# A change to a kernel

A Trainium2 kernel in raw Bass. Each change is traced through the code before it is run; then its result is given, and at the end why.

## The inputs

From the reference program:

~~~python
kernel_name = 'mk_seq_preln_d1_jaxref_r8_f7b0b5'
_drawn_inputs = setup_inputs
def setup_inputs(seed: int=0):
    np.random.seed(seed)
    _w = jnp.asarray
    def _L0_attn_setup():
        import jax, jax.numpy as jnp
        import numpy as np
        import math
        DIM, NHEAD, WINDOW = (128, 16, 128)
        DK = DIM // NHEAD
        key = jax.random.key(seed)
        k1, k2, k3 = jax.random.split(key, 3)
        x = jax.random.normal(k1, (4, 256, DIM), dtype=jnp.float32)
        w_qkv = jax.random.normal(k2, (3 * DIM, DIM), dtype=jnp.float32) * (1.0 / math.sqrt(DIM))
        w_proj = jax.random.normal(k3, (DIM, DIM), dtype=jnp.float32) * (1.0 / math.sqrt(DIM))
        return {'x': x, 'w_qkv': w_qkv, 'w_proj': w_proj}
    _L0_attn_in = _L0_attn_setup()
    def _L0_ffn_setup():
        import jax, jax.numpy as jnp
        import numpy as np
        TOPK = 8
        BN_EPS = 1e-05
        key = jax.random.key(seed)
        ks = jax.random.split(key, 5)
        b, n, d = (2, 128, 128)
        h, nk, kd = (8, 32, 128)
        ne = nk * nk
        scale = 0.02
        return {'inputs': jax.random.normal(ks[0], (b, n, d), jnp.float32), 'gamma': jnp.ones((d,), jnp.float32), 'beta': jnp.zeros((d,), jnp.float32), 'w_q': jax.random.normal(ks[1], (2 * h * kd, d), jnp.float32) * scale, 'keys': jax.random.normal(ks[2], (h, nk, 2, kd), jnp.float32) * scale, 'key_in': jax.random.normal(ks[3], (ne, d), jnp.float32) * scale, 'key_out': jax.random.normal(ks[4], (ne, d), jnp.float32) * scale}
    _L0_ffn_in = _L0_ffn_setup()
    _d = {'L0_attn_x': _L0_attn_in['x'], 'L0_attn_w_qkv': _L0_attn_in['w_qkv'], 'L0_attn_w_proj': _L0_attn_in['w_proj'], 'L0_ffn_gamma': _L0_ffn_in['gamma'], 'L0_ffn_beta': _L0_ffn_in['beta'], 'L0_ffn_w_q': _L0_ffn_in['w_q'], 'L0_ffn_keys': _L0_ffn_in['keys'], 'L0_ffn_key_in': _L0_ffn_in['key_in'], 'L0_ffn_key_out': _L0_ffn_in['key_out']}
    _x0 = _d['L0_attn_x']
    _d['L0_attn_x'] = jax.random.normal(jax.random.fold_in(jax.random.key(seed), 1), (16, 512, 128), dtype=_x0.dtype)
    del _x0
    return _d
def setup_inputs(seed=0):
    import zlib
    import numpy as np
    out = dict(_drawn_inputs(seed))
    spreads = {'L0_ffn_gamma': (1.0, 0.6), 'L0_ffn_beta': (0.0, 0.8)}
    factors = {'L0_ffn_w_q': 8.0, 'L0_ffn_keys': 8.0, 'L0_ffn_key_in': 8.0, 'L0_ffn_key_out': 8.0}
    for name, (base, spread) in spreads.items():
        noise = np.random.default_rng([zlib.crc32(name.encode()), seed]).standard_normal(out[name].shape)
        drawn = base * np.exp(spread * noise) if base else spread * noise
        out[name] = jnp.asarray(drawn.astype(out[name].dtype))
    for name, factor in factors.items():
        out[name] = (out[name] * factor).astype(out[name].dtype)
    return out
~~~

## The kernel

This version passes the check below. Parts that the changes do not touch are left out, as marked.

~~~python
from contextlib import ExitStack
import numpy as np
import concourse.bass as bass
from concourse import mybir
F32 = mybir.dt.float32
BF16 = mybir.dt.bfloat16
ACT = mybir.ActivationFunctionType
ALU = mybir.AluOpType
AX = mybir.AxisListType
P = 128
SEQS = 16
T = 512
TILES = T // P
# ... lines 14 to 28 stand in the diff
        return ctx.enter_context(nc.sbuf_tensor(name, shape, dt))
    def ps(name, shape, dt=F32):
        return ctx.enter_context(nc.psum_tensor(name, shape, dt))
    def sem(name):
        return ctx.enter_context(nc.semaphore(name))
    xs = x.rearrange("(s i p) c -> s p i c", i=TILES, p=P)
    x1s = x1_out.rearrange("(s i p) c -> s p i c", i=TILES, p=P)
    x2Ts = x2T_out.rearrange("c (s n) -> s c n", n=T)
    q_parts = nc.dram_tensor("q_parts", (3, P, T), BF16, kind="Internal").ap()
    k_parts = nc.dram_tensor("k_parts", (3, P, T), BF16, kind="Internal").ap()
    m_parts = nc.dram_tensor("m_parts", (3, H, T), BF16, kind="Internal").ap()
    wq = sb("wq", [P, 3 * P])
# ... lines 41 to 48 stand in the diff
    mv = sb("mv", [P, TILES, 2])
    ve = sb("ve", [P, TILES])
    half = sb("half", [P, TILES])
    rs = sb("rs", [P, TILES])
    xn = sb("xn", [P, TILES, P])
    xnT = [sb(f"xnT{b}", [P, T]) for b in range(2)]
    qp = sb("qp", [P, 3, T], BF16)
    kp = sb("kp", [P, 3, T], BF16)
    rq = sb("rq", [P, T])
    rk = sb("rk", [P, T])
    Q = [sb(f"Q{b}", [P, H, T], BF16) for b in range(2)]
    K = [sb(f"K{b}", [P, H, T], BF16) for b in range(2)]
    V = [sb(f"V{b}", [P, 2 * VSUB + SLOT_V]) for b in range(2)]
    mx = sb("mx", [P, H, TILES])
    mp = sb("mp", [HT, 3, P], BF16)
    rm = sb("rm", [HT, P])
    PT = sb("PT", [P, 8, SLOT_PT])
    U = [sb(f"U{b}", [P, 2, T]) for b in range(2)]
    rec = sb("rec", [P, 2, 2 * H])
    A = sb("A", [P, TILES, P])
    AT = sb("AT", [P, T])
    X1 = sb("X1", [P, TILES, P])
    t6 = sb("t6", [P, TILES, 6])
    tv = sb("tv", [P, TILES, 2])
    te = sb("te", [P, TILES])
    trs = sb("trs", [P, TILES])
    X2 = sb("X2", [P, TILES, P])
    X2T = sb("X2T", [P, T])
    SX = ps("SX", [P, 2, 256])
    SY = ps("SY", [P, 2, 512])
    TX = ps("TX", [P, 2, 256])
    TY = ps("TY", [P, 2, 512])
    PV = ps("PV", [P, T])
    MB = ps("MB", [P, TILES, P])
    names = ("waits_passed max_parts_stored memory_loaded keys_merged keys_copied consts_loaded "
             "v_pads_set k_ones_set x_variance x_rstd x_loaded xn_ready xn_turned xnT_ready q_product "
             "q_part1 q_rest q_part2 q_part3 k_product k_part1 k_rest k_part2 k_part3 v_product "
             "v_ready q_stored k_stored heads_0_7_loaded heads_8_15_loaded outer_scores inner_scores "
             "outer_maxima inner_maxima outer_scoresT inner_scoresT outer_exp inner_exp exp_masked "
             "values_product values_copied maxima_turned max_part1 max_rest max_part2 max_part3 "
             "max_rows_loaded att_turned att_normed attT_product attT_copied projected x1_ready "
             "x1_variance x1_rstd x2_ready x2_turned x2T_ready bn_stats_ready residual_loaded "
# ... lines 91 to 105 stand in the diff
    def bank_free(pe, name, t, c):
        at = ORDER.index(name)
        for back in range(1, len(SHARED) + 1):
            j, dt = (at - back) % len(SHARED), -1 if back > at else 0
            _, _, off, sname, per, nth = SHARED[j]
            if 0 <= c + dt + off < SEQS:
                pe.wait_ge(S[sname], (t + dt + off) * per + nth)
                return
    def await_(eng, semaphore, count):
        eng.wait_ge(semaphore, count)
        eng.sem_inc(S["waits_passed"], 1)
    def v_slots(b):
        x = VSUB + SLOT_V // 2
        return V[b][:, 0:2 * x].rearrange("p (s x) -> p s x", s=2)[:, :, 0:VSUB].rearrange("p s (m w) -> p s m w", w=SLOT_V)
    block = ctx.enter_context(nc.Block())
# ... lines 121 to 127 stand in the diff
        sp.wait_ge(S["x_loaded"], 16)
        sp.dma_start(xin[1][:, :, :], xs[1]).then_inc(S["x_loaded"], 16)
        sp.wait_ge(S["x_loaded"], 32)
        for dst, src in [(WQF[:, :, :], w_q.rearrange("(g k) d -> k g d", k=P)), (KT[:, :], keysT)] + extra[1:]:
            sp.dma_start(dst, src).then_inc(S["memory_loaded"], 16)
# ... lines 133 to 150 stand in the diff
                    await_(sp, S["x1_ready"], t - 2)
                sp.dma_start(xres[:, :, :], xs[t - 2]).then_inc(S["residual_loaded"], 16)
            if 0 <= c - 1 < SEQS:
                await_(sp, S["max_part3"], (t - 1) * 2 + 2)
                shift_rows(t - 1, 1, (c - 1) % 2)
# ... lines 156 to 163 stand in the diff
                await_(sp, S["q_stored"], 16 * (t + 2))
                await_(sp, S["k_stored"], 16 * (t + 2))
                if c - 1 >= 0:
                    await_(sp, S["inner_scoresT"], (t - 1) * H + 8)
                if c >= 0 and c + 2 < SEQS:
                    sp.dma_start(xin[c % 2][:, :, :], xs[t + 2]).then_inc(S["x_loaded"], 16)
                if c <= 0:
                    sp.wait_ge(S["k_ones_set"], c + 2)
                back(t + 1, 0, (c + 1) % 2)
            if 0 <= c < SEQS:
                await_(sp, S["max_part3"], t * 2 + 1)
                shift_rows(t, 0, c % 2)
            if 0 <= c - 2 < SEQS:
                if c == SEQS + 1:
                    x1_first, x2T_first = first
                    sp.wait_ge(S["x1_stored"], 16)
# ... lines 180 to 182 left out
                await_(sp, S["x1_ready"], t - 1)
                sp.dma_start(x1s[t - 2], X1[:, :, :]).then_inc(S["x1_stored"], 16)
                await_(sp, S["x2T_ready"], t - 1)
                sp.dma_start(x2Ts[t - 2], X2T[:, :]).then_inc(S["x2T_stored"], 16)
            if 0 <= c + 1 < SEQS:
                if c - 1 >= 0:
                    await_(sp, S["inner_scoresT"], (t - 1) * H + 16)
                back(t + 1, 1, (c + 1) % 2)
        steps(sp, step)
        await_(sp, S["first_loaded"], 32)
        await_(sp, S["x1_stored"], 16 * SEQS)
        await_(sp, S["x2T_stored"], 16 * SEQS)
    @block.gpsimd
    def _(pool):
        nc.gpsimd.memset(half[:, :], -0.5).then_inc(S["v_pads_set"], 1)
        for b in range(2):
            nc.gpsimd.memset(V[b][:, :], 0.0).then_inc(S["v_pads_set"], 1)
        pool.wait_ge(S["v_pads_set"], 3)
        for b in range(2):
            nc.gpsimd.memset(v_slots(b)[:, :, :, DK:DK + 1], 1.0).then_inc(S["v_pads_set"], 1)
# ... lines 203 to 206 left out
        def step(t, c):
            for h in range(H):
# ... lines 209 to 211 left out
                if 0 <= c - 1 < SEQS:
                    pt = PT[:, h % 8, :]
                    y = pt[:, 512:1280].rearrange("p (j n) -> p j n", j=2)
                    await_(pool, S["outer_exp"], (t - 1) * H + h + 1)
                    mask(pt[:, 128:256], False, False).then_inc(S["exp_masked"], 1)
                    mask(pt[:, 256:384], False, True).then_inc(S["exp_masked"], 1)
# ... lines 218 to 224 stand in the diff
    @block.scalar
    def _(act):
        act.wait_ge(S["v_pads_set"], 5)
# ... lines 228 to 237 stand in the diff
                        act.wait_ge(S["v_product"], t)
                    nc.scalar.copy(xnT[1 - b][:, :].rearrange("p (i n) -> p i n", n=P), MB[:, :, :]).then_inc(S["xnT_ready"], 1)
                for hh, nm, src, dst, r, sc in ((5, "q", MB, qp, rq, DK ** -0.5), (7, "k", MB, kp, rk, 1.0)):
                    if h == hh and 0 <= c + 1 < SEQS:
                        act.wait_ge(S[nm + "_product"], t + 2)
                        if c >= 0:
                            act.wait_ge(S[nm + "_stored"], 16 * (t + 1))
                        nc.scalar.mul(dst[:, 0, :].rearrange("p (i n) -> p i n", n=P), src[:, :, :], sc).then_inc(S[nm + "_part1"], 1)
                    if h == hh + 1 and 0 <= c + 1 < SEQS:
                        act.wait_ge(S[nm + "_rest"], t + 2)
                        nc.scalar.copy(dst[:, 1, :], r[:, :]).then_inc(S[nm + "_part2"], 1)
                if h == 8 and c == -1:
                    act.wait_ge(S["keys_merged"], 1)
                    nc.scalar.copy(KM[:, :], MB[:, :, :].rearrange("p i n -> p (i n)")).then_inc(S["keys_copied"], 1)
                if h == 13 and 0 <= c < SEQS:
                    act.wait_ge(S["v_product"], t + 1)
                    if c >= 2:
# ... lines 255 to 261 stand in the diff
                        nc.scalar.copy(U[(c - ds_) % 2][:, g // 2, :], PV[:, :]).then_inc(S["values_copied"], 1)
                if h == 11 and 0 <= c - 2 < SEQS:
                    act.wait_ge(S["attT_product"], t - 1)
                    nc.scalar.copy(AT[:, :].rearrange("p (i n) -> p i n", n=P), MB[:, :, :]).then_inc(S["attT_copied"], 1)
                if h == 15 and 0 <= c - 2 < SEQS:
                    act.wait_ge(S["x2_turned"], t - 1)
                    if c - 2 >= 1:
# ... lines 269 to 291 stand in the diff
    @block.vector
    def _(dve):
        def stats(part, s, src, a6, av, ae, s1, s2, to):
            if part == 0:
                for i in range(TILES):
                    nc.vector.bn_stats(a6[:, i, :], src[:, i, :]).then_inc(s1, 1)
                return
            await_(dve, s1, (s + 1) * TILES)
            for i in range(TILES):
                nc.vector.bn_aggr(av[:, i, :], a6[:, i, :]).then_inc(s2, 1)
            dve.wait_ge(s2, (s + 1) * TILES)
            nc.vector.tensor_scalar(ae[:, :], av[:, :, 1], EPS, None, ALU.add).then_inc(to, 1)
        def norm(src, av, r, dst, to):
# ... lines 305 to 316 stand in the diff
                if 0 <= c < SEQS:
                    n = t * H + h + 1
                    dve.wait_ge(S["outer_scores"], n)
                    if h == 0 and c >= 1:
                        dve.wait_ge(S["maxima_turned"], t * 2 - 1)
# ... lines 322 to 333 stand in the diff
                if h == 1 and 0 <= c + 1 < SEQS:
                    stats(1, t + 1, xin[1 - b], st6, mv, ve, S["x_stats"], S["x_means"], S["x_variance"])
                if h == 3 and 0 <= c + 1 < SEQS:
                    dve.wait_ge(S["x_rstd"], t + 2)
                    if c >= 0:
# ... lines 339 to 448 stand in the diff
                    pe.transpose(MB[0:HT, 0, :], mx[:, 8:16, :].rearrange("p h i -> p (h i)"), idf[:, :]).then_inc(S["maxima_turned"], 1)
                if h == 9 and 0 <= c < SEQS:
                    bank_free(pe, "mt0", t, c)
                    pe.wait_ge(S["inner_maxima"], t * H + 8)
                    pe.transpose(MB[0:HT, 0, :], mx[:, 0:8, :].rearrange("p h i -> p (h i)"), idf[:, :]).then_inc(S["maxima_turned"], 1)
                if h == 4 and 0 <= c + 1 < SEQS:
                    bank_free(pe, "xnT", t, c)
                    pe.wait_ge(S["xn_ready"], t + 2)
                    for i in range(TILES):
                        o = pe.transpose(MB[:, i, :], xn[:, i, :], idf[:, :])
                    o.then_inc(S["xn_turned"], 1)
                if h == 5 and 0 <= c + 1 < SEQS:
                    bank_free(pe, "q", t, c)
                    pe.wait_ge(S["xnT_ready"], t + 2)
                    pe.matmul(MB[:, :, :], wq[:, 0:P], xnT[1 - b][:, :], start=True, stop=True).then_inc(S["q_product"], 1)
                if h == 7 and 0 <= c + 1 < SEQS:
                    bank_free(pe, "k", t, c)
                    pe.matmul(MB[:, :, :], wq[:, P:2 * P], xnT[1 - b][:, :], start=True, stop=True).then_inc(S["k_product"], 1)
                if h == 8 and c == -1:
                    pe.wait_ge(S["memory_loaded"], 16 * (2 + len(extra) - 1))
                    pe.wait_ge(S["k_rest"], 1)
# ... lines 470 to 480 left out
                for i, sl in enumerate(ASLOT):
                    if h == sl and 0 <= c - 2 < SEQS:
# ... lines 483 to 487 left out
                        o.then_inc(S["att_turned"], 1)
                if h == 11 and 0 <= c - 2 < SEQS:
                    bank_free(pe, "at", t, c)
                    for i in range(TILES):
                        o = pe.transpose(MB[:, i, :], A[:, i, :], idf[:, :])
                    o.then_inc(S["attT_product"], 1)
                if h == 12 and 0 <= c - 2 < SEQS:
                    bank_free(pe, "pj", t, c)
                    for i in range(TILES):
                        o = pe.matmul(MB[:, i, :], AT[:, i * P:(i + 1) * P], wp[:, :], start=True, stop=True)
                    o.then_inc(S["projected"], 1)
                if h == 15 and 0 <= c - 2 < SEQS:
                    bank_free(pe, "x2T", t, c)
                    pe.wait_ge(S["x2_ready"], t - 1)
                    for i in range(TILES):
# ... lines 503 to 512 stand in the diff
GN = GT * P
FH = 8
NK = 32
NE = NK * NK
BLK = NE // P
TOPK = 8
# ... lines 519 to 526 left out
def ffn(nc, ctx, x1, x2T, KM, key_in, key_out, gb, ident, bnst, first, out):
    def sb(name, shape, dt=F32):
        return ctx.enter_context(nc.sbuf_tensor(name, shape, dt))
    def ps(name, shape, dt=F32):
        return ctx.enter_context(nc.psum_tensor(name, shape, dt))
    def sem(name):
        return ctx.enter_context(nc.semaphore(name))
# ... lines 534 to 541 left out
    X2T = [first[1], sb("X2T1", [P, GN])]
    X1 = [first[0], sb("X11", [P, GT, P])]
# ... lines 544 to 546 left out
    SIM = [sb(f"SIM{b}", [P, 2, FH, NK]) for b in range(4)]
# ... lines 548 to 559 left out
    MB = ps("MB2", [P, GN])
# ... lines 561 to 567 left out
    S = {n: sem("f_" + n) for n in names}
# ... lines 569 to 576 left out
    def wait_pos(eng, s, v):
        if not isinstance(v, int) or v > 0:
            eng.wait_ge(s, v)
    def await_(eng, semaphore, count):
        eng.wait_ge(semaphore, count)
        eng.sem_inc(S["waits_passed"], 1)
    block = ctx.enter_context(nc.Block())
    @block.sync
    def _(sp):
        sp.sem_inc(S["x2T_loaded"], 16)
        sp.sem_inc(S["x1_loaded"], 16)
        def group(g, b, more):
            real = not (isinstance(g, int) and g == 0)
            if more:
                await_(sp, S["x2T_loaded"], (g + 1) * 16)
                if real:
                    await_(sp, S["bn_rows"], g)
                    await_(sp, S["expert_copied"], g * BLK)
                sp.dma_start(X2T[1 - b][:, :], x2Tg[g + 1]).then_inc(S["x2T_loaded"], 16)
            if real:
                store(g - 1, 1 - b)
            if more:
                await_(sp, S["x1_loaded"], (g + 1) * 16)
                sp.dma_start(X1[1 - b][:, :, :], x1g[g + 1]).then_inc(S["x1_loaded"], 16)
        def store(g, b):
            await_(sp, S["out_copied"], (g + 1) * GT)
            sp.dma_start(outg[g], OUT[b][:, :, :]).then_inc(S["out_stored"], 16)
            await_(sp, S["out_stored"], (g + 1) * 16)
        steps(sp, group)
        store(GROUPS - 1, 1)
    def pair_sums(eng, j, h, q):
        sx = SIM[q][:, 0, h, :].unsqueeze(2).broadcast_to([P, NK, NK])
        sy = SIM[q][:, 1, h, :].unsqueeze(1).broadcast_to([P, NK, NK])
        return eng.tensor_tensor(SUM[(q * FH + h) % RING][:, :].rearrange("p (i j) -> p i j", i=NK), sx, sy, ALU.add)
    def sum_buffer_free(eng, j, h):
        wait_pos(eng, S["weights_masked"], j * FH + h - RING + 1)
    @block.gpsimd
    def _(pool):
# ... lines 615 to 627 left out
    def _(act):
        def sim_copy(j, q):
            act.wait_ge(S["sim_product"], j + 1)
            nc.scalar.copy(SIM[q][:, :, :, :].rearrange("p a h k -> p (a h k)"), MB[:, :]).then_inc(S["sim_copied"], 1)
# ... lines 632 to 636 left out
        def o_copy(g, b, e):
            act.wait_ge(S["expert_product"], g * BLK + e + 1)
            nc.scalar.copy(GE[b][:, e, :], MB[:, :]).then_inc(S["expert_copied"], 1)
        def bnt(g, b):
            act.wait_ge(S["x2T_loaded"], (g + 1) * 16)
            nc.scalar.activation(BNT[b][:, :], X2T[b][:, :], ACT.Identity, scale=ab[:, 0:1], bias=ab[:, 1:2]).then_inc(S["bn_rows"], 1)
# ... lines 643 to 702 left out
    def _(dve):
# ... lines 704 to 713 left out
        def choose(part, j, r, q):
            if part == 0:
                await_(dve, S["sim_copied"], j + 1)
            if part < 4:
                for e in range(4 * part, 4 * part + 4):
                    to = M8X[q] if e < FH else M8Y[q]
# ... lines 720 to 722 left out
            if part == 4:
# ... lines 724 to 730 left out
                nc.vector.tensor_tensor(CD[:, :, 16:20], x[:, :, 4:8], y[:, :, 0:1].broadcast_to([P, FH, 4]), ALU.add).then_inc(S["candidates"], 1)
            if part == 5:
                await_(dve, S["candidates"], j + 1)
# ... lines 734 to 737 left out
                nc.vector.tensor_tensor(D8[:, :, :], TOP[q][:, :, :], CD[:, :, 0:1].broadcast_to([P, FH, TOPK]), ALU.subtract).then_inc(S["top_less_max"], 1)
            if part == 6:
                dve.wait_ge(S["top_exp"], j + 1)
                nc.vector.tensor_reduce(Z[:, :], E8[:, :, :], AX.X, ALU.add).then_inc(S["exp_sum"], 1)
            if part == 7:
                dve.wait_ge(S["log_sum"], j + 1)
                nc.vector.scalar_tensor_tensor(out=NB[q][:, :], in0=LZ[:, :], scalar=-1.0, in1=TOP[q][:, :, 0], op0=ALU.mult, op1=ALU.subtract).then_inc(S["bias_ready"], 1)
        dve.wait_ge(S["x2T_loaded"], 16)
        nc.vector.tensor_scalar(BNT[0][:, :], X2T[0][:, :], ab[:, 0:1], ab[:, 1:2], ALU.mult, ALU.add).then_inc(S["bn_rows"], 1)
        for part in range(8):
            choose(part, 0, 0, 0)
        def experts(j, g, b, k):
# ... lines 750 to 752 left out
            nc.vector.tensor_tensor(CT[k % 2][:, :, :], WT[:, :, :], GE[b][:, :, k * P:(k + 1) * P], ALU.mult).then_inc(S["experts_weighted"], 1)
        def group(g, b, more):
            for k in range(GT):
# ... lines 756 to 759 left out
                for h in range(FH):
# ... lines 761 to 767 left out
                    nc.vector.scalar_tensor_tensor(out=W[h % WRING][:, :], in0=SUM[(k * FH + h) % RING][:, :], scalar=TOP[q][:, h, TOPK - 1:TOPK],
                                                   in1=E[h % 2][:, :], op0=ALU.is_ge, op1=ALU.mult).then_inc(S["weights_masked"], 1)
# ... lines 770 to 772 left out
    def _(pe):
        def similar(j, b, k):
            pe.matmul(MB[:, :], BNT[b][:, k * P:(k + 1) * P], KM[:, :], start=True, stop=True).then_inc(S["sim_product"], 1)
        def o_block(b, e):
            pe.matmul(MB[:, :], key_in[:, e * P:(e + 1) * P], X2T[b][:, :], start=True, stop=True).then_inc(S["expert_product"], 1)
# ... lines 778 to 830 left out
def program(nc, x, w_qkvT, w_projT, ident, identb, band, w_q, keysT, key_inT, key_out, gb, out):
    x1 = nc.dram_tensor("x1", (SEQS * T, P), F32, kind="Internal").ap()
    x2T = nc.dram_tensor("x2T", (P, SEQS * T), F32, kind="Internal").ap()
    with ExitStack() as both:
        def sb(name, shape):
            return both.enter_context(nc.sbuf_tensor(name, shape, F32))
# ... lines 837 to 841 left out
        bnst = sb("bnst", [P, SEQS, 6])
        first = [sb("X1_first", [P, TILES, P]), sb("X2T_first", [P, T])]
        extra = [(idf[:, :], ident), (KI[:, :], key_inT), (KO[:, :, :], key_out), (GB[:, :], gb)]
        with ExitStack() as ctx:
            attention(nc, ctx, x, w_qkvT, w_projT, identb, band, w_q, keysT, idf, bnst, KM, extra, x1, x2T, first)
        with ExitStack() as ctx:
            ffn(nc, ctx, x1, x2T, KM, KI, KO, GB, idf, bnst, first, out)
def kernel(L0_attn_x, L0_attn_w_qkv, L0_attn_w_proj, L0_ffn_gamma, L0_ffn_beta, L0_ffn_w_q, L0_ffn_keys,
           L0_ffn_key_in, L0_ffn_key_out):
    import ml_dtypes
    import numpy as np
    import concourse.bacc as bacc
    from concourse.bass_utils import run_bass_kernel_spmd
    w = np.asarray(L0_attn_w_qkv).reshape(3, P, P)
    dh = [w[n].reshape(H, DK, P).transpose(1, 0, 2).reshape(P, P) for n in range(2)]
# ... lines 857 to 869 stand in the diff
        "key_out": np.asarray(L0_ffn_key_out).reshape(BLK, P, P).transpose(1, 0, 2),
        "gb": np.stack([np.asarray(L0_ffn_gamma), np.asarray(L0_ffn_beta)], axis=1),
    }
    arrays = {name: np.ascontiguousarray(a) for name, a in arrays.items()}
    nc = bacc.Bacc("TRN2", target_bir_lowering=False, num_devices=1)
    args = {name: nc.dram_tensor("in_" + name, a.shape, mybir.dt.from_np(a.dtype), kind="ExternalInput").ap()
            for name, a in arrays.items()}
    out = nc.dram_tensor("out_0", (SEQS * T, P), F32, kind="ExternalOutput").ap()
    program(nc, out=out, **args)
    ran = run_bass_kernel_spmd(nc, [{"in_" + name: a for name, a in arrays.items()}], core_ids=[0])
    return ran.results[0]["out_0"].reshape(SEQS, T, P)
~~~

## The check

Each version is built for the chip and then run in the instruction-level simulator with its race detector on. The run must end, and the outputs must be finite and agree with the reference within bounds. A version can fail by a data race, a semaphore race, a deadlock, NaN or inf, wrong values, a read of memory that it has not written, or a refusal by the build. The simulator fills memory that was never written with NaN and refuses most reads of bytes that still belong to an earlier tile.

## Change 1, to the kernel above

~~~diff
--- before.py
+++ after.py
@@ -14,15 +14,17 @@
 H = 16
 DK = P // H
 EPS = 1e-5
-TERMS = 9
-KQ = TERMS * DK
+TERMS = ((0, 3), (1, 2), (2, 1))
+KQ = DK * sum(n for _, n in TERMS)
 SHIFT = 3
+HALF = P // 2
+LOADS = 16 * 2 * sum(1 + n for _, n in TERMS)
 HT = H // 2 * TILES
 TWO_ONES = float(np.array([0x3F803F80], np.uint32).view(np.float32)[0])
 SLOT_V = 32
 SLOT_PT = 1280
-VSLOT = ((6, 1), (10, 1), (14, 1), (2, 2))
-ASLOT = (3, 8)
+VSLOT = ((4, 1), (8, 1), (12, 1), (0, 2))
+ASLOT = (6, 8)
 VSUB = TILES * H // 2 * SLOT_V
 def attention(nc, ctx, x, w_qkvT, w_projT, identb, band, w_q, keysT, idf, bnst, KM, extra, x1_out, x2T_out, first):
     def sb(name, shape, dt=F32):
@@ -41,8 +43,8 @@
     wp = sb("wp", [P, P])
     WQF = sb("WQF", [P, 2 * FH, P])
     KT = sb("KT", [P, 2 * FH * NK])
-    idb = sb("idb", [P, P], BF16)
-    bandb = sb("bandb", [P, 2 * P], BF16)
+    idb = sb("idb", [P, 2, P], BF16)
+    bandb = sb("bandb", [P, 2, 3 * P], BF16)
     xin = [sb(f"xin{b}", [P, TILES, P]) for b in range(2)]
     xres = sb("xres", [P, TILES, P])
     st6 = sb("st6", [P, TILES, 6])
@@ -91,15 +93,15 @@
              "x1_stored x2T_stored x_stats x_means sums_inverted x1_stats x1_means first_loaded").split()
     S = {n: sem("a_" + n) for n in names}
     def steps(eng, do):
-        for t in (-1, 0, 1):
+        for t in (-1, 0, 1, 2):
             do(t, t)
-        with eng.Fori(0, 6) as i:
-            do(i * 2 + 2, 2)
+        with eng.Fori(0, 5) as i:
             do(i * 2 + 3, 3)
-        for t in (14, 15, 16, 17):
+            do(i * 2 + 4, 4)
+        for t in (13, 14, 15, 16, 17):
             do(t, t)
-    SHARED = [(1, "mt1", -1, "max_rest", 2, 2), (3, "att0", -2, "att_normed", 2, 1), (4, "xnT", 1, "xnT_ready", 1, 1),
-              (5, "q", 1, "q_rest", 1, 1), (7, "k", 1, "k_rest", 1, 1), (8, "att1", -2, "att_normed", 2, 2),
+    SHARED = [(1, "mt1", -1, "max_rest", 2, 2), (4, "xnT", 1, "xnT_ready", 1, 1), (5, "q", 1, "q_rest", 1, 1),
+              (6, "att0", -2, "att_normed", 2, 1), (7, "k", 1, "k_rest", 1, 1), (8, "att1", -2, "att_normed", 2, 2),
               (9, "mt0", 0, "max_rest", 2, 1), (11, "at", -2, "attT_copied", 1, 1),
               (12, "pj", -2, "x1_ready", 1, 1), (13, "v", 0, "v_ready", 1, 1), (15, "x2T", -2, "x2T_ready", 1, 1)]
     ORDER = [n for _, n, *_ in SHARED]
@@ -121,7 +123,7 @@
     @block.sync
     def _(sp):
         sp.dma_start(xin[0][:, :, :], xs[0]).then_inc(S["x_loaded"], 16)
-        for dst, src in ((wq[:, :], w_qkvT), (wp[:, :], w_projT), (idb[:, :], identb), (bandb[:, :], band)):
+        for dst, src in ((wq[:, :], w_qkvT), (wp[:, :], w_projT), (idb[:, :, :], identb), (bandb[:, :, :], band)):
             sp.dma_start(dst, src).then_inc(S["consts_loaded"], 16)
         for dst, src in extra[:1]:
             sp.dma_start(dst, src).then_inc(S["consts_loaded"], 16)
@@ -133,18 +135,19 @@
         def back(t, half_, b):
             hs = slice(8 * half_, 8 * half_ + 8)
             to = S["heads_0_7_loaded"] if half_ == 0 else S["heads_8_15_loaded"]
-            for a in range(3):
-                sp.dma_start(K[b][24 * a:24 * a + 24, hs, :],
-                             k_parts.rearrange("a (d h) n -> (a d) h n", h=H)[:, hs, :]).then_inc(to, 16)
-                for e in range(3):
-                    r = 24 * a + 8 * e
-                    sp.dma_start(Q[b][r:r + 8, hs, :],
-                                 q_parts[a].rearrange("(d h) n -> d h n", h=H)[:, hs, :]).then_inc(to, 16)
+            for r in (0, HALF):
+                for e, n in TERMS:
+                    sp.dma_start(K[b][r:r + DK * n, hs, :],
+                                 k_parts[0:n].rearrange("a (d h) n -> (a d) h n", h=H)[:, hs, :]).then_inc(to, 16)
+                    for a in range(n):
+                        sp.dma_start(Q[b][r + DK * a:r + DK * a + DK, hs, :],
+                                     q_parts[e].rearrange("(d h) n -> d h n", h=H)[:, hs, :]).then_inc(to, 16)
+                    r += DK * n
         def shift_rows(t, half_, b):
             hs = slice(8 * half_, 8 * half_ + 8)
             sp.dma_start(m_parts[:, hs, :].rearrange("r h (i n) -> (h i) r n", n=P), mp[:, :, :]).then_inc(S["max_parts_stored"], 16)
             await_(sp, S["max_parts_stored"], 16 * (2 * t + half_ + 1))
-            sp.dma_start(Q[b][KQ:KQ + 3, hs, :], m_parts[:, hs, :]).then_inc(S["max_rows_loaded"], 16)
+            sp.dma_start(Q[b][HALF + KQ:HALF + KQ + SHIFT, hs, :], m_parts[:, hs, :]).then_inc(S["max_rows_loaded"], 16)
         def step(t, c):
             if 0 <= c - 2 < SEQS:
                 if c - 3 >= 0:
@@ -156,8 +159,8 @@
             if 0 <= c + 1 < SEQS:
                 await_(sp, S["q_part3"], t + 2)
                 if c >= 0:
-                    await_(sp, S["heads_0_7_loaded"], 16 * 12 * (t + 1))
-                    await_(sp, S["heads_8_15_loaded"], 16 * 12 * (t + 1))
+                    await_(sp, S["heads_0_7_loaded"], LOADS * (t + 1))
+                    await_(sp, S["heads_8_15_loaded"], LOADS * (t + 1))
                 sp.dma_start(q_parts.rearrange("a p n -> p a n"), qp[:, :, :]).then_inc(S["q_stored"], 16)
                 await_(sp, S["k_part3"], t + 2)
                 sp.dma_start(k_parts.rearrange("a p n -> p a n"), kp[:, :, :]).then_inc(S["k_stored"], 16)
@@ -218,7 +221,7 @@
                     await_(pool, S["inner_exp"], (t - 1) * H + h + 1)
                     mask(y[:, :, 0:128], True, True).then_inc(S["exp_masked"], 1)
                     mask(y[:, :, 256:384], True, False).then_inc(S["exp_masked"], 1)
-                if h == 13 and 0 <= c - 2 < SEQS:
+                if h == 14 and 0 <= c - 2 < SEQS:
                     pool.wait_ge(S["x1_variance"], t - 1)
                     nc.gpsimd.tensor_tensor(trs[:, :], te[:, :], half[:, :], ALU.pow).then_inc(S["x1_rstd"], 1)
         steps(pool, step)
@@ -228,10 +231,25 @@
         def step(t, c):
             b = c % 2
             for h in range(H):
+                if 0 <= c - 1 < SEQS:
+                    pt = PT[:, h % 8, :]
+                    n = (t - 1) * H + h + 1
+                    act.wait_ge(S["outer_scoresT"], n)
+                    if h >= 8:
+                        act.wait_ge(S["values_product"], (t - 1) * 4 + (h - 8) // 4 + 1)
+                    elif c - 1 >= 1:
+                        act.wait_ge(S["values_product"], (t - 2) * 4 + 2 + h // 4 + 1)
+                    nc.scalar.activation(pt[:, 0:512], TX[:, :, :].rearrange("p j n -> p (j n)"), ACT.Exp).then_inc(S["outer_exp"], 1)
+                    act.wait_ge(S["inner_scoresT"], n)
+                    nc.scalar.activation(pt[:, 512:1280].rearrange("p (j n) -> p j n", j=2), TY[:, :, 0:384], ACT.Exp).then_inc(S["inner_exp"], 1)
                 if h == 1 and 0 <= c - 1 < SEQS:
-                    shift(t - 1, 2)
+                    shift_part1(t - 1, 2)
+                if h == 2 and 0 <= c - 1 < SEQS:
+                    shift_part2(t - 1, 2)
                 if h == 9 and 0 <= c < SEQS:
-                    shift(t, 1)
+                    shift_part1(t, 1)
+                if h == 10 and 0 <= c < SEQS:
+                    shift_part2(t, 1)
                 if h == 4 and 0 <= c + 1 < SEQS:
                     act.wait_ge(S["xn_turned"], t + 2)
                     if c - 1 >= 0:
@@ -255,7 +273,7 @@
                         act.wait_ge(S["values_product"], (t - 1) * 4)
                     nc.scalar.copy(v_slots(b)[:, :, :, 0:DK], MB[:, :, :].rearrange("p (s i) (m d) -> p s (i m) d", s=2, d=DK)).then_inc(S["v_ready"], 1)
                 for g, (sl, ds_) in enumerate(VSLOT):
-                    if g % 2 and h == sl and 0 <= c - ds_ < SEQS:
+                    if g % 2 and h == sl + 3 and 0 <= c - ds_ < SEQS:
                         act.wait_ge(S["values_product"], (t - ds_) * 4 + g + 1)
                         if c - ds_ >= 2:
                             act.wait_ge(S["att_turned"], (t - ds_ - 1) * 2)
@@ -269,23 +287,13 @@
                         act.wait_ge(S["x2T_stored"], 16 * (t - 2))
                         act.wait_ge(S["bn_stats_ready"], t - 2)
                     nc.scalar.copy(X2T[:, :].rearrange("p (i n) -> p i n", n=P), MB[:, :, :]).then_inc(S["x2T_ready"], 1)
-                if 0 <= c - 1 < SEQS:
-                    pt = PT[:, h % 8, :]
-                    n = (t - 1) * H + h + 1
-                    act.wait_ge(S["outer_scoresT"], n)
-                    if h >= 8:
-                        act.wait_ge(S["values_product"], (t - 1) * 4 + (h - 8) // 4 + 1)
-                    elif c - 1 >= 1:
-                        act.wait_ge(S["values_product"], (t - 2) * 4 + 2 + h // 4 + 1)
-                    nc.scalar.activation(pt[:, 0:512], TX[:, :, :].rearrange("p j n -> p (j n)"), ACT.Exp).then_inc(S["outer_exp"], 1)
-                    act.wait_ge(S["inner_scoresT"], n)
-                    nc.scalar.activation(pt[:, 512:1280].rearrange("p (j n) -> p j n", j=2), TY[:, :, 0:384], ACT.Exp).then_inc(S["inner_exp"], 1)
-        def shift(s, nth):
+        def shift_part1(s, nth):
             act.wait_ge(S["maxima_turned"], s * 2 + nth)
             prev = (s * 2 + nth - 1)
             if not isinstance(prev, int) or prev >= 1:
                 act.wait_ge(S["max_rows_loaded"], prev * 16)
             nc.scalar.mul(mp[:, 0, :], MB[0:HT, 0, :], -1.0).then_inc(S["max_part1"], 1)
+        def shift_part2(s, nth):
             act.wait_ge(S["max_rest"], s * 2 + nth)
             nc.scalar.copy(mp[:, 1, :], rm[:, :]).then_inc(S["max_part2"], 1)
         steps(act, step)
@@ -305,12 +313,54 @@
             for i in range(TILES):
                 o = nc.vector.tensor_scalar(dst[:, i, :], src[:, i, :], av[:, i, 0:1], r[:, i:i + 1], ALU.subtract, ALU.mult)
             o.then_inc(to, 1)
-        def shift(s, nth):
+        def shift_rest(s, nth):
             dve.wait_ge(S["max_part1"], s * 2 + nth)
             nc.vector.scalar_tensor_tensor(out=rm[:, :], in0=MB[0:HT, 0, :], scalar=-1.0, in1=mp[:, 0, :],
                                            op0=ALU.mult, op1=ALU.subtract).then_inc(S["max_rest"], 1)
+        def shift_part3(s, nth):
             dve.wait_ge(S["max_part2"], s * 2 + nth)
             nc.vector.tensor_tensor(mp[:, 2, :], rm[:, :], mp[:, 1, :], ALU.subtract).then_inc(S["max_part3"], 1)
+        def x2_stats(t):
+            dve.wait_ge(S["x2T_ready"], t + 1)
+            nc.vector.bn_stats(bnst[:, t, :] if isinstance(t, int) else bnst[:, bass.ds(t, 1), :].rearrange("p o n -> p (o n)"), X2T[:, :]).then_inc(S["bn_stats_ready"], 1)
+        def between(t, c, h):
+            if h == 2 and 0 <= c - 1 < SEQS:
+                shift_rest(t - 1, 2)
+            if h == 3 and 0 <= c - 1 < SEQS:
+                shift_part3(t - 1, 2)
+            if h == 10 and 0 <= c < SEQS:
+                shift_rest(t, 1)
+            if h == 11 and 0 <= c < SEQS:
+                shift_part3(t, 1)
+            for hh, nm, dst, r, sc in ((5, "q", qp, rq, DK ** -0.5), (7, "k", kp, rk, 1.0)):
+                if h == hh + 1 and 0 <= c + 1 < SEQS:
+                    dve.wait_ge(S[nm + "_part1"], t + 2)
+                    nc.vector.scalar_tensor_tensor(out=r[:, :].rearrange("p (i n) -> p i n", n=P), in0=MB[:, :, :], scalar=sc,
+                                                   in1=dst[:, 0, :].rearrange("p (i n) -> p i n", n=P),
+                                                   op0=ALU.mult, op1=ALU.subtract).then_inc(S[nm + "_rest"], 1)
+                if h == hh + 2 and 0 <= c + 1 < SEQS:
+                    dve.wait_ge(S[nm + "_part2"], t + 2)
+                    nc.vector.tensor_tensor(dst[:, 2, :], r[:, :], dst[:, 1, :], ALU.subtract).then_inc(S[nm + "_part3"], 1)
+            for i, sl in enumerate(ASLOT):
+                if h == sl + 1 and 0 <= c - 2 < SEQS:
+                    n = (t - 2) * 2 + i + 1
+                    dve.wait_ge(S["att_turned"], n)
+                    hv = MB[:, :, :].rearrange("p g (h e) -> p (g h) e", e=SLOT_V // 2)
+                    nc.vector.reciprocal(rec[:, i, :], hv[:, :, DK]).then_inc(S["sums_inverted"], 1)
+                    dve.wait_ge(S["sums_inverted"], n)
+                    nc.vector.tensor_tensor(A[:, 2 * i:2 * i + 2, :].rearrange("p i (h d) -> p (i h) d", d=DK), hv[:, :, 0:DK],
+                                            rec[:, i, :].unsqueeze(2).broadcast_to([P, 2 * H, DK]), ALU.mult).then_inc(S["att_normed"], 1)
+            if h == 13 and 0 <= c - 2 < SEQS:
+                dve.wait_ge(S["projected"], t - 1)
+                dve.wait_ge(S["residual_loaded"], 16 * (t - 1))
+                if c - 2 >= 1:
+                    dve.wait_ge(S["x1_stored"], 16 * (t - 2))
+                nc.vector.tensor_tensor(X1[:, :, :], MB[:, :, :], xres[:, :, :], ALU.add).then_inc(S["x1_ready"], 1)
+            if h == 15 and 0 <= c - 2 < SEQS:
+                dve.wait_ge(S["x1_rstd"], t - 1)
+                norm(X1, tv, trs, X2, S["x2_ready"])
+            if h == 1 and 0 <= c - 3 < SEQS:
+                x2_stats(t - 3)
         def step(t, c):
             b = c % 2
             for h in range(H):
@@ -322,12 +372,10 @@
                     if h == 8 and c >= 1:
                         dve.wait_ge(S["maxima_turned"], t * 2)
                     nc.vector.tensor_reduce(mx[:, h, 0:4:3], SX[:, :, :], AX.X, ALU.max).then_inc(S["outer_maxima"], 1)
-                    dve.wait_ge(S["inner_scores"], n)
+                between(t, c, h)
+                if 0 <= c < SEQS:
+                    dve.wait_ge(S["inner_scores"], 2 * n)
                     nc.vector.tensor_reduce(mx[:, h, 1:3], SY[:, :, 0:384], AX.X, ALU.max).then_inc(S["inner_maxima"], 1)
-                if h == 1 and 0 <= c - 1 < SEQS:
-                    shift(t - 1, 2)
-                if h == 9 and 0 <= c < SEQS:
-                    shift(t, 1)
                 if h == 0 and 0 <= c + 1 < SEQS:
                     dve.wait_ge(S["x_loaded"], 16 * (t + 2))
                     stats(0, t + 1, xin[1 - b], st6, mv, ve, S["x_stats"], S["x_means"], S["x_variance"])
@@ -339,110 +387,97 @@
                         dve.wait_ge(S["xn_turned"], t + 1)
                     norm(xin[1 - b], mv, rs, xn, S["xn_ready"])
                 if c == -1 and h in (4, 7):
-                    both = K[0 if h == 4 else 1][64:P, :, :].rearrange("p h n -> p (h n)").bitcast(F32)
+                    both = K[0 if h == 4 else 1][HALF:P, :, :].rearrange("p h n -> p (h n)").bitcast(F32)
                     nc.vector.memset(both, TWO_ONES).then_inc(S["k_ones_set"], 1)
-                for hh, nm, dst, r, sc in ((5, "q", qp, rq, DK ** -0.5), (7, "k", kp, rk, 1.0)):
-                    if h == hh and 0 <= c + 1 < SEQS:
-                        dve.wait_ge(S[nm + "_part1"], t + 2)
-                        nc.vector.scalar_tensor_tensor(out=r[:, :].rearrange("p (i n) -> p i n", n=P), in0=MB[:, :, :], scalar=sc,
-                                                       in1=dst[:, 0, :].rearrange("p (i n) -> p i n", n=P),
-                                                       op0=ALU.mult, op1=ALU.subtract).then_inc(S[nm + "_rest"], 1)
-                    if h == hh + 1 and 0 <= c + 1 < SEQS:
-                        dve.wait_ge(S[nm + "_part2"], t + 2)
-                        nc.vector.tensor_tensor(dst[:, 2, :], r[:, :], dst[:, 1, :], ALU.subtract).then_inc(S[nm + "_part3"], 1)
-                for i, sl in enumerate(ASLOT):
-                    if h == sl and 0 <= c - 2 < SEQS:
-                        n = (t - 2) * 2 + i + 1
-                        dve.wait_ge(S["att_turned"], n)
-                        hv = MB[:, :, :].rearrange("p g (h e) -> p (g h) e", e=SLOT_V // 2)
-                        nc.vector.reciprocal(rec[:, i, :], hv[:, :, DK]).then_inc(S["sums_inverted"], 1)
-                        dve.wait_ge(S["sums_inverted"], n)
-                        nc.vector.tensor_tensor(A[:, 2 * i:2 * i + 2, :].rearrange("p i (h d) -> p (i h) d", d=DK), hv[:, :, 0:DK],
-                                                rec[:, i, :].unsqueeze(2).broadcast_to([P, 2 * H, DK]), ALU.mult).then_inc(S["att_normed"], 1)
-                if h == 12 and 0 <= c - 2 < SEQS:
-                    dve.wait_ge(S["projected"], t - 1)
-                    dve.wait_ge(S["residual_loaded"], 16 * (t - 1))
-                    if c - 2 >= 1:
-                        dve.wait_ge(S["x1_stored"], 16 * (t - 2))
-                    nc.vector.tensor_tensor(X1[:, :, :], MB[:, :, :], xres[:, :, :], ALU.add).then_inc(S["x1_ready"], 1)
                 if h == 13 and 0 <= c - 2 < SEQS:
                     dve.wait_ge(S["x1_ready"], t - 1)
                     stats(0, t - 2, X1, t6, tv, te, S["x1_stats"], S["x1_means"], S["x1_variance"])
+                if h == 14 and 0 <= c - 2 < SEQS:
                     stats(1, t - 2, X1, t6, tv, te, S["x1_stats"], S["x1_means"], S["x1_variance"])
-                if h == 14 and 0 <= c - 2 < SEQS:
-                    dve.wait_ge(S["x1_rstd"], t - 1)
-                    norm(X1, tv, trs, X2, S["x2_ready"])
-            if 0 <= c - 2 < SEQS:
-                dve.wait_ge(S["x2T_ready"], t - 1)
-                nc.vector.bn_stats(bnst[:, t - 2, :] if isinstance(t, int) else bnst[:, bass.ds(t - 2, 1), :].rearrange("p o n -> p (o n)"), X2T[:, :]).then_inc(S["bn_stats_ready"], 1)
+            if c == SEQS + 1:
+                x2_stats(t - 2)
         steps(dve, step)
     @block.tensor
     def _(pe):
         pe.wait_ge(S["consts_loaded"], 80)
         pe.wait_ge(S["v_pads_set"], 5)
-        HI, LO = bandb[:, 0:P], bandb[:, P:2 * P]
-        def scores(t, c, h):
-            b, n = c % 2, t * H + h + 1
-            if h == 0:
-                pe.wait_ge(S["heads_0_7_loaded"], 192 * (t + 1))
-            if h == 8:
-                pe.wait_ge(S["heads_8_15_loaded"], 192 * (t + 1))
-            def tile(out, i, k0, k1, clear=True):
-                pe.matmul(out, Q[b][0:KQ, h, i * P:(i + 1) * P], K[b][0:KQ, h, k0 * P:k1 * P],
+        ROWS_A, ROWS_B = slice(0, HALF), slice(HALF, P)
+        def heads(t, c, h):
+            scores, scoresT = 0 <= c < SEQS, 0 <= c - 1 < SEQS
+            n, m = t * H + h + 1, (t - 1) * H + h + 1
+            q, k, qT, kT = Q[c % 2], K[c % 2], Q[(c - 1) % 2], K[(c - 1) % 2]
+            def tile(out, r, i, k0, k1, clear=True):
+                pe.matmul(out, q[r:r + KQ, h, i * P:(i + 1) * P], k[r:r + KQ, h, k0 * P:k1 * P],
                           start=clear, stop=False, skip_group_check=True)
-            def outside(out, band_):
-                return pe.matmul(out, idb[:, :], band_, start=False, stop=True, skip_group_check=True)
-            if c > 0 or h > 0:
-                pe.wait_ge(S["outer_maxima"], n - 1)
-            tile(SX[:, 0, :], 0, 0, 2)
-            tile(SX[:, 1, :], 3, 2, 4, False)
-            outside(SX[:, :, :].rearrange("p j n -> p (j n)")[:, P:3 * P], bandb[:, :]).then_inc(S["outer_scores"], 1)
-            if c > 0 or h > 0:
-                pe.wait_ge(S["inner_maxima"], n - 1)
-            for n, i in enumerate((1, 2)):
-                tile(SY[:, n, 0:3 * P], i, i - 1, i + 2)
-                outside(SY[:, n, 0:P], LO)
-                o = outside(SY[:, n, 2 * P:3 * P], HI)
-            o.then_inc(S["inner_scores"], 1)
-        def scoresT(t, c, h):
-            s = t - 1
-            b, n = (c - 1) % 2, s * H + h + 1
-            R = KQ + SHIFT
-            if h == 0:
-                pe.wait_ge(S["max_rows_loaded"], 32 * s + 16)
-            if h == 8:
-                pe.wait_ge(S["max_rows_loaded"], 32 * s + 32)
-            def tile(out, j, q0, q1):
-                return pe.matmul(out[:, 0:(q1 - q0) * P], K[b][0:R, h, j * P:(j + 1) * P], Q[b][0:R, h, q0 * P:q1 * P],
+            def outside(out, rows, low, band_):
+                return pe.matmul(out, idb[rows, low, :], bandb[rows, low, band_], start=False, stop=True, skip_group_check=True)
+            def tileT(out, j, q0, q1):
+                r = slice(HALF, HALF + KQ + SHIFT)
+                return pe.matmul(out[:, 0:(q1 - q0) * P], kT[r, h, j * P:(j + 1) * P], qT[r, h, q0 * P:q1 * P],
                                  start=True, stop=True, skip_group_check=True)
-            if c > 1 or h > 0:
-                pe.wait_ge(S["outer_exp"], n - 1)
-            tile(TX[:, 0, :], 0, 0, 2)
-            tile(TX[:, 1, :], 3, 2, 4).then_inc(S["outer_scoresT"], 1)
-            if c > 1 or h > 0:
-                pe.wait_ge(S["inner_exp"], n - 1)
-            tile(TY[:, 0, :], 1, 0, 3)
-            tile(TY[:, 1, :], 2, 1, 4).then_inc(S["inner_scoresT"], 1)
+            if scores and h == 0:
+                pe.wait_ge(S["heads_0_7_loaded"], LOADS * (t + 1))
+            if scores and h == 8:
+                pe.wait_ge(S["heads_8_15_loaded"], LOADS * (t + 1))
+            if scoresT and h == 0:
+                pe.wait_ge(S["max_rows_loaded"], 32 * (t - 1) + 16)
+            if scoresT and h == 8:
+                pe.wait_ge(S["max_rows_loaded"], 32 * (t - 1) + 32)
+            sx = SX[:, :, :].rearrange("p j n -> p (j n)")
+            if scores:
+                if c > 0 or h > 0:
+                    pe.wait_ge(S["outer_maxima"], n - 1)
+                tile(SX[:, 0, :], 0, 0, 0, 2)
+            if scoresT:
+                if c > 1 or h > 0:
+                    pe.wait_ge(S["outer_exp"], m - 1)
+                tileT(TX[:, 0, :], 0, 0, 2)
+            if scores:
+                tile(SX[:, 1, :], 0, 3, 2, 4, False)
+            if scoresT:
+                tileT(TX[:, 1, :], 3, 2, 4).then_inc(S["outer_scoresT"], 1)
+            if scores:
+                outside(sx[:, P:P + 192], ROWS_A, 0, slice(0, 192))
+            if scoresT:
+                if c > 1 or h > 0:
+                    pe.wait_ge(S["inner_exp"], m - 1)
+                tileT(TY[:, 0, :], 1, 0, 3)
+            if scores:
+                outside(sx[:, P + HALF:3 * P], ROWS_A, 1, slice(HALF, 2 * P)).then_inc(S["outer_scores"], 1)
+            if scoresT:
+                tileT(TY[:, 1, :], 2, 1, 4).then_inc(S["inner_scoresT"], 1)
+            if scores:
+                if c > 0 or h > 0:
+                    pe.wait_ge(S["inner_maxima"], n - 1)
+                tile(SY[:, 0, 0:3 * P], 0, 1, 0, 3)
+                tile(SY[:, 1, 0:3 * P], HALF, 2, 1, 4)
+                for low in range(2):
+                    for i, rows in enumerate((ROWS_A, ROWS_B)):
+                        ends = SY[:, i, :].rearrange("p (a n) -> p a n", n=2 * P)[:, :, 0:P]
+                        o = outside(ends, rows, low, slice(P, 3 * P))
+                        if low:
+                            o.then_inc(S["inner_scores"], 1)
         SPAN = [(0, 0, 2), (512, 0, 3), (896, 1, 4), (256, 2, 4)]
-        def values(s, c, g):
+        def values(s, c, g, j):
             b = c % 2
-            pe.wait_ge(S["exp_masked"], (s * H + 4 * g + 4) * 4)
-            if g == 0:
+            if j == 0:
+                pe.wait_ge(S["exp_masked"], (s * H + 4 * g + 4) * 4)
+            if j == 0 and g == 0:
                 pe.wait_ge(S["v_ready"], s + 1)
-            if g % 2 == 0 and (c > 0 or g > 0):
+            if j == 0 and g % 2 == 0 and (c > 0 or g > 0):
                 pe.wait_ge(S["values_copied"], s * 2 + g // 2)
-            for j, (at, q0, q1) in enumerate(SPAN):
-                for e in range(4):
-                    h, slot = 4 * g + e, g % 2 * VSUB + (j * 8 + g // 2 * 4 + e) * SLOT_V
-                    o = pe.matmul(PV[32 * e:32 * e + 32, q0 * P:q1 * P], V[b][:, slot:slot + SLOT_V],
-                                  PT[:, h % 8, at:at + (q1 - q0) * P], start=(j == 0 and g % 2 == 0), stop=(j == 3 and g % 2 == 1),
-                                  skip_group_check=True)
-            o.then_inc(S["values_product"], 1)
+            at, q0, q1 = SPAN[j]
+            for e in range(4):
+                h, slot = 4 * g + e, g % 2 * VSUB + (j * 8 + g // 2 * 4 + e) * SLOT_V
+                o = pe.matmul(PV[32 * e:32 * e + 32, q0 * P:q1 * P], V[b][:, slot:slot + SLOT_V],
+                              PT[:, h % 8, at:at + (q1 - q0) * P], start=(j == 0 and g % 2 == 0), stop=(j == 3 and g % 2 == 1),
+                              skip_group_check=True)
+            if j == 3:
+                o.then_inc(S["values_product"], 1)
         def step(t, c):
             b = c % 2
             for h in range(H):
-                if 0 <= c < SEQS:
-                    scores(t, c, h)
+                heads(t, c, h)
                 if h == 1 and 0 <= c - 1 < SEQS:
                     bank_free(pe, "mt1", t, c)
                     pe.wait_ge(S["inner_maxima"], t * H)
@@ -503,10 +538,8 @@
                         o = pe.transpose(MB[:, i, :], X2[:, i, :], idf[:, :])
                     o.then_inc(S["x2_turned"], 1)
                 for g, (sl, ds_) in enumerate(VSLOT):
-                    if h == sl and 0 <= c - ds_ < SEQS:
-                        values(t - ds_, c - ds_, g)
-                if 0 <= c - 1 < SEQS:
-                    scoresT(t, c, h)
+                    if sl <= h < sl + 4 and 0 <= c - ds_ < SEQS:
+                        values(t - ds_, c - ds_, g, h - sl)
         steps(pe, step)
 GROUPS = 16
 GT = 4
@@ -857,13 +890,15 @@
     by_sub = np.arange(P).reshape(2, 2, 4, DK).transpose(1, 0, 2, 3).reshape(P)
     by_tile = np.arange(P).reshape(2, 2, 4, DK).transpose(0, 2, 1, 3).reshape(P)
     keep = np.arange(P)[None, :] >= np.arange(P)[:, None]
+    high, low = np.where(keep.T, 0, -1e30), np.where(keep, 0, -1e30)
+    band = np.concatenate([high, low, high], axis=1)
     arrays = {
         "x": np.asarray(L0_attn_x).reshape(SEQS * T, P),
         "w_qkvT": np.concatenate([dh[0].T, dh[1].T, w[2].T[:, by_sub]], axis=1),
         "w_projT": np.asarray(L0_attn_w_proj).T[by_tile],
         "ident": np.eye(P, dtype=np.float32),
-        "identb": np.eye(P, dtype=np.float32).astype(ml_dtypes.bfloat16),
-        "band": np.concatenate([np.where(keep.T, 0, -1e30), np.where(keep, 0, -1e30)], axis=1).astype(ml_dtypes.bfloat16),
+        "identb": np.tile(np.eye(P, dtype=np.float32).reshape(2, P // 2, P).transpose(1, 0, 2), (2, 1, 1)).astype(ml_dtypes.bfloat16),
+        "band": np.tile(band.reshape(2, P // 2, 3 * P).transpose(1, 0, 2), (2, 1, 1)).astype(ml_dtypes.bfloat16),
         "w_q": np.asarray(L0_ffn_w_q),
         "keysT": np.asarray(L0_ffn_keys).transpose(3, 2, 0, 1).reshape(P, 2 * FH * NK),
         "key_inT": np.asarray(L0_ffn_key_in).T,
~~~

### Trace

1. The diff, in order.
 - Constants: `TERMS` becomes pairs, `KQ`=8·6=48, `HALF`=64, `LOADS`=16·2·9=288, and VSLOT and ASLOT move.
 - `idb` becomes [P,2,P], `bandb` [P,2,3P].
 - `steps` peels -1..2, loops t=3..12 with c=3,4, then runs 13..17.
 - SHARED: att0 moves to h=6.
 - `back` fills both partition halves; shift rows go to `HALF + KQ`.
 - Pool's `x1_rstd` moves to h=14.
 - ACT: exp moves first in each h, shift is split in two, and the odd-group U copy moves to `sl + 3`.
 - DVE: `between` sits between the outer and inner maxima, inner waits on `2 * n`, and x2 stats come a step late.
 - PE: `heads` interleaves scores and scoresT over row halves, and `values` is split by j.
 - Host arrays for identity and band change.

2. Loads. Per half, `for r in (0, HALF)` runs 1+3, 1+2 and 1+1 DMAs, so 18·16=288=LOADS. Rows from r: 0..23, 24..39, 40..47. K holds k parts 0..n-1, and Q holds part e n times. All pairs with e+a≤2 are present. The dropped q1·k2 is about 2^-24 relative, harmless. SP's `LOADS * (t + 1)` and PE's wait agree.

3. Are the shift rows right? tileT reads 64..114. K rows 112..114 are ones from `K[...][HALF:P]`, before the loads of 64..111 by `k_ones_set` ≥ c+2. Q rows 112..114 come from `shift_rows`, waited for by `max_rows_loaded`. Scores read only rows 0..47 or 64..111, so a shift DMA during scores touches other partitions.

4. Band algebra. `idb[r,low,m]` is eye[64·low + r%64, m], and the band is cut alike, so each `outside` adds the band only to output rows of that half. SX, low=0: rows below 64 mask high columns up to 127 and low columns up to 128+62, within 0..191. Low=1: high columns start at 65 and all low ones count, within 64..255. Outputs P..P+191 and P+64..3P-1 are 192 wide each. SY: `ends` is columns 0..127 and 256..383, given band P..3P-1, that is low then high, as before. Zero times -1e30 stays finite.

5. Do two row tiles write one bank? The Trainium skill's PSUM page says TensorE writes from different row tiles into one bank and quadrant collide. SX is one bank, written only from rows 0..63. TX and both TY banks are written only from 64..127. SY bank 0 is written from the lower half, bank 1 from the upper, in `tile` and `outside` both. PV and MB take writes from all 128 rows. No bank is shared by two row halves.

6. Accumulation bits. SX0 starts and clears the bank, SX1 with `False` overwrites clear columns, and both outsides add over written columns. SY tiles start in separate banks. PV: j=0 of even g starts in each quadrant, and other writes between the j pieces go to other banks, so its bits survive.

7. `inner_scores` rises by 2 per head (A and B at low=1), DVE waits `2 * n`. PE cannot touch SY of the next head before `inner_maxima` n-1, so 2n is met only by both. The TensorE page says matmuls complete in order, which covers the single increments on the other banks.

8. MB order by h: mt1 1, xnT 4, q 5, att0 6, k 7, att1 8, mt0 9, at 11, pj 12, v 13, x2T 15. SHARED matches. c=17, att0: q, xnT and mt1 are out of range, and the previous step's x2T (s=14) is chosen, correctly. The bank_free lines for att are left out.

9. Values. g=0 at h=4..7 needs masks of heads 0..3; g=1 at 8..11, g=2 at 12..15, g=3 at the next step's 0..3 follow. PT reuse: exp h=8 waits `(t-1)*4+1`, made at PE h=7; exp h=12 waits +2, from h=11; exp h=0 waits `(t-2)*4+3`, from the prior h=15; exp h=4 waits +4, from this step's h=3. PV: g=0 waits (t-1)*2 copies, the last at ACT h=3; g=2 waits one more, from ACT h=11. V overwrite at h=13 waits (t-1)*4, complete at h=3.

10. With c=3, `if c - ds_ >= 2` is false for g=3 at every odd loop trip. Is U overwritten early? U of s-2=t-4 was transposed in PE step t-2, before the matmul whose `values_product` ACT awaits, so it is ordered.

11. Deadlock across `between`. At h=6, PE issues heads(6), then att0 waits `q_rest`. DVE makes it after outer maxima 6, which needs only heads(6) outer scores, and after `q_part1` from ACT h=5. At h=7, k waits att_normed, made by DVE h=7 from att_turned. `q_part3` before it needs ACT h=6 `q_part2`, which needs `q_rest`. At h=8, att1 waits `k_rest` at DVE 8, from ACT 7. At h=9, mt0 waits att_normed at DVE 9, after `k_part2` from ACT 8. mt0 then leads to part1 (ACT 9), rest (DVE 10), and PE h=11. mt1: ACT 1, DVE 2, part3 3, then SP, before scoresT h=8 waits 32(t-1)+32.

12. Tail of a step. pj at PE 12, `x1_ready` at DVE 13, v at PE 13. Variance comes at DVE 14, pool at its h=14 needs only exp 14, norm at DVE 15 follows outer maxima 15, and PE 15 transposes. heads(15) needed only inner maximum 14. No cycle appears. The place of `x_rstd` on pool is left out and unchanged.

13. Late x2 stats. Step t, h=1 waits `x2T_ready` t-2, from ACT h=15 of step t-1. ACT at h=15 of step t waits `bn_stats_ready` t-2, raised at h=1. Indices 0..14 come at c=3..17, and the closing call adds 15. Is X2 overwritten too soon after the end wait was removed? Norm at h=15 follows that h=1 wait, which implies the s=t-3 transposes finished.

14. Q/K reuse: `inner_scoresT` (t-1)*H+8 is on the last matmul of head 7, after every read of those heads. The second half waits +16. mx reuse waits 2t-1 and 2t, unchanged.

15. Operands: starts at 0 and 64 with 48, 51 or 64 rows are legal row tiles, and both operands start alike. SBUF grows 1.25 KiB near 190 KiB, below 208.

16. Nothing found fails. The riskiest access is the shared use of the array by both row halves. It closes on `tile(SY[:, 1, 0:3 * P], HALF, ...)` with `enumerate((ROWS_A, ROWS_B))`, which keep one half per bank, and on DVE's `2 * n`. The forecast is a pass, with residual doubt in the left-out lines.

Verdict before the run: it passes the check (chance of passing: 85 in 100).

### Result

The version passed the check. It also gave the right result on a Trainium2 chip.

## Why change 1 passed

A near version deadlocked:

~~~text
DeadlockException: Deadlock detected!
simulate(): machine quiescent with 33 timeline(s) still parked — deadlock:
  core 0 I-1985: parked on SemWait { wait: SyncWait { sync_type: semaphore, id: 158, ant_name: Some("a_bn_stats_ready"), wait_mode: sem_ge_reg, wait_value: None, wait_reg: Some("Activation_tmp_1627") }, receive_overhead_ns: 8 }
  core 0 I-2579: parked on SemWait { wait: SyncWait { sync_type: semaphore, id: 130, ant_name: Some("a_outer_scores"), wait_mode: sem_ge_reg, wait_value: None, wait_reg: Some("DVE_tmp_2576") }, receive_overhead_ns: 7 }
[cut]
~~~

From that version to this one:

~~~diff
--- before.py
+++ after.py
@@ -94,10 +94,10 @@
     S = {n: sem("a_" + n) for n in names}
     def steps(eng, do):
-        for t in (-1, 0, 1):
+        for t in (-1, 0, 1, 2):
             do(t, t)
-        with eng.Fori(0, 6) as i:
-            do(i * 2 + 2, 2)
+        with eng.Fori(0, 5) as i:
             do(i * 2 + 3, 3)
-        for t in (14, 15, 16, 17):
+            do(i * 2 + 4, 4)
+        for t in (13, 14, 15, 16, 17):
             do(t, t)
     SHARED = [(1, "mt1", -1, "max_rest", 2, 2), (4, "xnT", 1, "xnT_ready", 1, 1), (5, "q", 1, "q_rest", 1, 1),
~~~

The easiest place to break is the late statistic. `x2_stats(t - 3)` runs only under `if h == 1 and 0 <= c - 3 < SEQS`, and in the loop `c` is a fixed stand-in, not the step. The passing version keeps it right with `for t in (-1, 0, 1, 2)` before the loop, then `do(i * 2 + 3, 3)` and `do(i * 2 + 4, 4)`. Both stand-ins satisfy the guard, so every step t=3..12 raises `bn_stats_ready` once, and ACT's wait for `t - 2` at h=15 is met.

The near version looped with c=2 and c=3. At c=2 the guard reads -1, so steps 2, 4, 6... emit no statistic. Step 3 brings the count to 1, step 4 adds none and does not wait, and step 5 brings it to 2 while ACT waits for 3. The message shows a register-valued wait on `a_bn_stats_ready`. It gives no step, so t=5 is traced from code. DVE parked on `a_outer_scores` is likely the consequence: PE needs `outer_exp` from the stopped ACT before it raises the next one.

The kernel before the change also looped with c=2, but its statistic was guarded by `0 <= c - 2 < SEQS`, which holds there. The rule comes from the code: where the waits assume that a guard's work raises a count, what the guard gives at one stand-in must hold for every step it represents.

The trace in hindsight. The forecast was right. Step 13 decides it: statistic `t - 3` gives the count `t - 2` that ACT wants. It lists "c=3..17" without saying that the loop has only c=3 and 4, so the guard that broke the near version was passed over, though step 1 had noted those values.

Step 2 is false in "The dropped q1·k2": counting parts from 0, three products go, q1·k2, q2·k1 and q2·k2.

Step 12 is false in "heads(15) needed only inner maximum 14": it also waits for `outer_maxima`, `outer_exp` and `inner_exp` of head 14. All come earlier, so no cycle arises.

Steps 8 and 12 rested partly on left-out lines, as did the total in step 15. The pass settles the doubt about left-out lines for these inputs, on simulator and chip.

To carry over. When a change delays work by a step in a kernel whose loop body is built with fixed stand-in indices, evaluate each new guard at every stand-in and check that the semaphore count grows on every trip by what the waits assume.
